# Reordering the projection phase's start-up: first layernorm, first row transposes, bias-row memsets and one activation load

A Trainium2 kernel in raw Bass, reviewed for correctness before it was run.

## The reference

~~~python
import numpy as np
import jax
import jax.numpy as jnp
def _softmax(x, axis=-1):
    return jax.nn.softmax(x, axis=axis)
def _gelu(x):
    return jax.nn.gelu(x, approximate=True)
def _silu(x):
    return jax.nn.silu(x)
def _sigmoid(x):
    return jax.nn.sigmoid(x)
def _layernorm(x, axis=-1, eps=1e-05):
    m = jnp.mean(x, axis=axis, keepdims=True)
    v = jnp.var(x, axis=axis, keepdims=True)
    return (x - m) / jnp.sqrt(v + eps)
def _scatter_add(tgt, idx, src, axis=0):
    return tgt.at[idx].add(src)
def _segment_sum(src, seg, n):
    return jax.ops.segment_sum(src, seg, n)
kernel_name = 'mk_flamingo_gated_d1_seqx_r4_0173ec'
def setup_inputs(seed: int=0):
    np.random.seed(seed)
    _w = jnp.asarray
    def _rec_inputs():
        import jax
        import jax.numpy as jnp
        _rk = jax.random.key(seed)
        x = 7.22e-05 + 1 * jax.random.normal(jax.random.fold_in(_rk, 1), (4, 512, 256), jnp.float32)
        _lenS = 512 - jax.random.randint(jax.random.fold_in(_rk, 7), (4,), 0, max(1, 512 // 4) + 1, jnp.int32)
        _lenS2 = 512 - jax.random.randint(jax.random.fold_in(_rk, 8), (4,), 0, max(1, 512 // 4) + 1, jnp.int32)
        _ctx_1024P = jax.random.normal(jax.random.fold_in(_rk, 11), (4, 16, 256), jnp.float32)
        _ctx_1024c = jax.random.dirichlet(jax.random.fold_in(_rk, 511), 0.3 * jnp.ones((16,), jnp.float32), (4, 512))
        _ctx_1024t = jnp.einsum('bsk,bkd->bsd', _ctx_1024c, _ctx_1024P)
        _ctx_1024t = _ctx_1024t * jax.lax.rsqrt(jnp.mean(jnp.square(_ctx_1024t)) + 1e-12) * 0.953939
        ctx_1024 = 4.13588e-05 + 0.999923 * (_ctx_1024t + 0.3 * jax.random.normal(jax.random.fold_in(_rk, 611), (4, 512, 256), jnp.float32))
        _g = jax.random.normal(jax.random.fold_in(_rk, 9001), (2, 1), jnp.float32)
        _g = jnp.sign(_g) * jnp.maximum(jnp.abs(_g), 1.0) + (_g == 0) * 1.0
        g_xattn = _g[0]
        g_ffn = _g[1]
        return (x, ctx_1024, g_xattn, g_ffn)
    x, ctx_1024, g_xattn, g_ffn = _rec_inputs()
    def _L0_xattn_setup():
        import jax, jax.numpy as jnp
        import numpy as np
        D_MODEL = 256
        NUM_HEADS = 16
        D_K = D_MODEL // NUM_HEADS
        def _split_heads(x):
            B, S, _ = x.shape
            return x.reshape(B, S, NUM_HEADS, D_K).transpose(0, 2, 1, 3)
        key = jax.random.key(seed)
        ks = jax.random.split(key, 11)
        B, S = (4, 512)
        s = 1.0 / np.sqrt(D_MODEL)
        return {'Q': jax.random.normal(ks[0], (B, S, D_MODEL), jnp.float32), 'K': jax.random.normal(ks[1], (B, S, D_MODEL), jnp.float32), 'V': jax.random.normal(ks[2], (B, S, D_MODEL), jnp.float32), 'Wq': jax.random.normal(ks[3], (D_MODEL, D_MODEL), jnp.float32) * s, 'bq': jax.random.normal(ks[4], (D_MODEL,), jnp.float32) * 0.01, 'Wk': jax.random.normal(ks[5], (D_MODEL, D_MODEL), jnp.float32) * s, 'bk': jax.random.normal(ks[6], (D_MODEL,), jnp.float32) * 0.01, 'Wv': jax.random.normal(ks[7], (D_MODEL, D_MODEL), jnp.float32) * s, 'bv': jax.random.normal(ks[8], (D_MODEL,), jnp.float32) * 0.01, 'Wo': jax.random.normal(ks[9], (D_MODEL, D_MODEL), jnp.float32) * s, 'bo': jax.random.normal(ks[10], (D_MODEL,), jnp.float32) * 0.01}
    _L0_xattn_all = _L0_xattn_setup()
    _L0_xattn_in = {k: v for k, v in _L0_xattn_all.items() if k in ('Wq', 'bq', 'Wk', 'bk', 'Wv', 'bv', 'Wo', 'bo')}
    del _L0_xattn_all
    def _L0_ffn_setup():
        import jax, jax.numpy as jnp
        import numpy as np
        E = 8
        TOPK = 2
        H = 256
        I = 256
        ISH = I * 2
        B, S = (2, 256)
        key = jax.random.key(seed)
        ks = jax.random.split(key, 7)
        s = 0.02
        return {'hidden_states': jax.random.normal(ks[0], (B, S, H), jnp.float32), 'w_router': jax.random.normal(ks[1], (H, E), jnp.float32) * s, 'fc1_w': jax.random.normal(ks[2], (E, H, 2 * I), jnp.float32) * s, 'fc2_w': jax.random.normal(ks[3], (E, I, H), jnp.float32) * s, 'gate_w': jax.random.normal(ks[4], (H, ISH), jnp.float32) * s, 'up_w': jax.random.normal(ks[5], (H, ISH), jnp.float32) * s, 'down_w': jax.random.normal(ks[6], (ISH, H), jnp.float32) * s}
    _L0_ffn_all = _L0_ffn_setup()
    _L0_ffn_in = {k: v for k, v in _L0_ffn_all.items() if k in ('w_router', 'fc1_w', 'fc2_w', 'gate_w', 'up_w', 'down_w')}
    del _L0_ffn_all
    return {'x': x, 'ctx_1024': ctx_1024, 'g_xattn': g_xattn, 'g_ffn': g_ffn, 'L0_xattn_Wq': _L0_xattn_in['Wq'], 'L0_xattn_bq': _L0_xattn_in['bq'], 'L0_xattn_Wk': _L0_xattn_in['Wk'], 'L0_xattn_bk': _L0_xattn_in['bk'], 'L0_xattn_Wv': _L0_xattn_in['Wv'], 'L0_xattn_bv': _L0_xattn_in['bv'], 'L0_xattn_Wo': _L0_xattn_in['Wo'], 'L0_xattn_bo': _L0_xattn_in['bo'], 'L0_ffn_w_router': _L0_ffn_in['w_router'], 'L0_ffn_fc1_w': _L0_ffn_in['fc1_w'], 'L0_ffn_fc2_w': _L0_ffn_in['fc2_w'], 'L0_ffn_gate_w': _L0_ffn_in['gate_w'], 'L0_ffn_up_w': _L0_ffn_in['up_w'], 'L0_ffn_down_w': _L0_ffn_in['down_w']}
def reference(x, ctx_1024, g_xattn, g_ffn, L0_xattn_Wq, L0_xattn_bq, L0_xattn_Wk, L0_xattn_bk, L0_xattn_Wv, L0_xattn_bv, L0_xattn_Wo, L0_xattn_bo, L0_ffn_w_router, L0_ffn_fc1_w, L0_ffn_fc2_w, L0_ffn_gate_w, L0_ffn_up_w, L0_ffn_down_w):
    import jax
    import jax.numpy as jnp
    def _L0_xattn_ref(Q, K, V, Wq, bq, Wk, bk, Wv, bv, Wo, bo):
        import jax, jax.numpy as jnp
        import numpy as np
        D_MODEL = 256
        NUM_HEADS = 16
        D_K = D_MODEL // NUM_HEADS
        def _split_heads(x):
            B, S, _ = x.shape
            return x.reshape(B, S, NUM_HEADS, D_K).transpose(0, 2, 1, 3)
        q = _split_heads(Q @ Wq.T + bq)
        k = _split_heads(K @ Wk.T + bk)
        v = _split_heads(V @ Wv.T + bv)
        scale = 1.0 / jnp.sqrt(jnp.asarray(D_K, jnp.float32))
        scores = jnp.einsum('bhqd,bhkd->bhqk', q, k) * scale
        attn = jax.nn.softmax(scores, axis=-1)
        ctx = jnp.einsum('bhqk,bhkd->bhqd', attn, v)
        B, H, S, Dk = ctx.shape
        ctx = ctx.transpose(0, 2, 1, 3).reshape(B, S, H * Dk)
        return ctx @ Wo.T + bo
    def _L0_ffn_ref(hidden_states, w_router, fc1_w, fc2_w, gate_w, up_w, down_w):
        import jax, jax.numpy as jnp
        import numpy as np
        E = 8
        TOPK = 2
        H = 256
        I = 256
        ISH = I * 2
        B, S = (2, 256)
        orig_shape = hidden_states.shape
        x = hidden_states.reshape(-1, orig_shape[-1])
        logits = x @ w_router
        top_logits, top_idx = jax.lax.top_k(logits, TOPK)
        scores = jax.nn.softmax(top_logits, axis=-1)
        flat_idx = top_idx.reshape(-1)
        sorted_idx = jnp.argsort(flat_idx)
        permuted = x[sorted_idx // TOPK]
        eid = flat_idx[sorted_idx]
        out_perm = jnp.zeros((permuted.shape[0], orig_shape[-1]), x.dtype)
        for e in range(E):
            m = (eid == e).astype(x.dtype)[:, None]
            h1 = permuted * m @ fc1_w[e]
            proj, gate = jnp.split(h1, 2, axis=-1)
            out_perm = out_perm + jax.nn.silu(proj) * gate @ fc2_w[e]
        unperm = jnp.zeros_like(out_perm).at[sorted_idx].set(out_perm)
        moe_out = (unperm.reshape(-1, TOPK, orig_shape[-1]) * scores[:, :, None]).sum(axis=1)
        moe_out = moe_out.reshape(orig_shape)
        shared = jax.nn.silu(hidden_states @ gate_w) * (hidden_states @ up_w) @ down_w
        return moe_out + shared
    x = x + jnp.tanh(g_xattn[0]) * _L0_xattn_ref(_layernorm(x, axis=-1), ctx_1024, ctx_1024, L0_xattn_Wq, L0_xattn_bq, L0_xattn_Wk, L0_xattn_bk, L0_xattn_Wv, L0_xattn_bv, L0_xattn_Wo, L0_xattn_bo)
    x = x + jnp.tanh(g_ffn[0]) * _L0_ffn_ref(_layernorm(x, axis=-1), L0_ffn_w_router, L0_ffn_fc1_w, L0_ffn_fc2_w, L0_ffn_gate_w, L0_ffn_up_w, L0_ffn_down_w)
    return x
_drawn_inputs = setup_inputs
def setup_inputs(seed=0):
    import zlib
    import numpy as np
    out = dict(_drawn_inputs(seed))
    spreads = {}
    factors = {'L0_xattn_bq': 8.0,
     'L0_xattn_bk': 8.0,
     'L0_xattn_bv': 8.0,
     'L0_xattn_bo': 7.774,
     'L0_ffn_w_router': 6.27,
     'L0_ffn_fc1_w': 5.414,
     'L0_ffn_fc2_w': 5.41,
     'L0_ffn_gate_w': 2.75,
     'L0_ffn_up_w': 2.721,
     'L0_ffn_down_w': 2.718}
    for name, (base, spread) in spreads.items():
        noise = np.random.default_rng([zlib.crc32(name.encode()), seed]).standard_normal(out[name].shape)
        drawn = base * np.exp(spread * noise) if base else spread * noise
        out[name] = jnp.asarray(drawn.astype(out[name].dtype))
    for name, factor in factors.items():
        out[name] = (out[name] * factor).astype(out[name].dtype)
    return out
~~~

## The kernel before

This version passed the check below.

Parts that the change does not touch are left out, as marked.

~~~python
from contextlib import ExitStack
import concourse.bass as bass
from concourse import mybir
P = 128
ALU = mybir.AluOpType
ACT = mybir.ActivationFunctionType
AX = mybir.AxisListType
F32 = mybir.dt.float32
BF16 = mybir.dt.bfloat16
U32 = mybir.dt.uint32
I32 = mybir.dt.int32
def flamingo_layer(nc, x, ctxT, g_xattn, g_ffn, WqT, bq, WkT, bk, WvT, bv, WoT, bo,
                   w_router, fc1_w, fc2_w, gate_w, up_w, down_w, out):
    B, S, D = x.shape
    H = 16
    DK = D // H
    T = B * S
    NT = T // P
    TB = S // P
    DC = D // P
    E = fc1_w.shape[0]
    I2 = fc1_w.shape[2]
    IE = I2 // 2
    ISH = gate_w.shape[1]
    IC = ISH // P
    G = 4
    NG = H // G
    GROUPS = B * NG
    TERMS = 6
    Q_PART = [0, 1, 2, 0, 1, 0]
    K_PART = [0, 0, 0, 1, 1, 2]
    KS = TERMS * DK
    KM = KS + 2
    VW = 2 * DK
    SLOTS = (2 * T + E * (P - 1)) // P
    UN = 3
    assert SLOTS % UN == 0
    PASSES = SLOTS // UN
    EPS = 1e-5
    q_scr = nc.dram_tensor("q_parts", (B, 3, D, S), BF16, kind="Internal").ap()
    k_scr = nc.dram_tensor("k_parts", (B, 3, D, S), BF16, kind="Internal").ap()
    v_scr = nc.dram_tensor("v_rows", (B, TB, P, H * VW), F32, kind="Internal").ap()
    slot_x = nc.dram_tensor("slot_x", (SLOTS * P, D), F32, kind="Internal").ap()
    slot_y = nc.dram_tensor("slot_y", (SLOTS * P, D), F32, kind="Internal").ap()
    with ExitStack() as stack:
        def sb(name, shape, dt=F32):
            return stack.enter_context(nc.sbuf_tensor(name, shape, dt))
        def sem(name):
            return stack.enter_context(nc.semaphore(name))
# ... lines 50 to 54 left out
        W = {n: sb(f"w_{n}", [P, DC, D]) for n in "qkvo"}
# ... lines 56 to 66 left out
        X = sb("X", [P, NT, D])
        CH = sb("CH", [P, NT, D])
        ZERO = sb("ZERO", [P, D])
# ... lines 70 to 78 left out
        PS = stack.enter_context(nc.psum_tensor("PS", [P, 8, 512], F32))
        fc1 = R3[:, :].rearrange("p (c e n) -> p c e n", c=DC, e=E)
        XN = R2[:, 0:2048].rearrange("p (s t d) -> p s t d", s=2, t=TB)
        XNT = R2[:, 2048:4096].rearrange("p (s c n) -> p s c n", s=2, c=DC)
        CT = R2[:, 4096:6144].rearrange("p (s c n) -> p s c n", s=2, c=DC)
        QF = R2[:, 6144:8192].rearrange("p (j n) -> p j n", j=4)
        VA = R3[:, 0:4096].rearrange("p (s t w) -> p s t w", s=2, t=TB)
        RQ = R3[:, 4096:5120].rearrange("p (j n) -> p j n", j=2)
        QP = R3[:, 5120:8192].bitcast(BF16).rearrange("p (j a n) -> p j a n", j=4, a=3)
        QS = [R1[:, 1024 * g:1024 * (g + 1)].bitcast(BF16).rearrange("p (h n) -> p h n", h=G) for g in range(NG)]
        KST = [R1[:, 4096 + 1024 * g:4096 + 1024 * (g + 1)].bitcast(BF16).rearrange("p (h n) -> p h n", h=G)
               for g in range(NG)]
        PT = R2[:, :].rearrange("p (k h n) -> p k h n", k=TB, h=G)
        VG = [R4[:, 512 * g:512 * (g + 1)].rearrange("p (k w) -> p k w", k=TB) for g in range(NG)]
        OT = [R4[:, 2048 + 512 * i:2048 + 512 * (i + 1)] for i in range(2)]
# ... lines 94 to 96 left out
        CTT = R2[:, 0:2048].rearrange("p (s c n) -> p s c n", s=2, c=DC)
        AO = R2[:, 2048:4096].rearrange("p (s n) -> p s n", s=4)
        H2T = R1[:, 0:4096].rearrange("p (c n) -> p c n", c=DC)
        SG = R2[:, 4096:5120].rearrange("p (s n) -> p s n", s=2)
        HS = R1[:, 4096:8192].rearrange("p (s c n) -> p s c n", s=2, c=IC)
        XG = R4[:, 0:768].rearrange("p (s d) -> p s d", s=UN)
        XGT = R4[:, 768:1536].rearrange("p (s d) -> p s d", s=UN)
        HE = R4[:, 1536:2304].rearrange("p (s d) -> p s d", s=UN)
        HET = R4[:, 2304:3072].rearrange("p (s d) -> p s d", s=UN)
        SE = R2[:, 5120:5888].rearrange("p (s d) -> p s d", s=UN)
        YE = R2[:, 5888:6656].rearrange("p (s d) -> p s d", s=UN)
        NGA = 8
        GA = R3[:, 0:2 * NGA * D].rearrange("p (s k d) -> p s k d", s=NGA, k=2)
        FO = R3[:, 4096:4096 + NGA * D].rearrange("p (s d) -> p s d", s=NGA)
        LG = sb("LG", [P, NT, E])
# ... lines 112 to 117 left out
        OH = sb("OH", [P, 3, NT, E])
        CU = sb("CU", [P, 2, NT, E])
# ... lines 120 to 129 left out
        w_in = {n: sem(f"w_in_{n}") for n in ("q", "k", "v", "o", "router", "shared", "fc1", "fc2", "small")}
        x_in = sems("x_in", B)
        ct_in = sems("ct_in", 2)
        const_ready, consts = sem("const_ready"), sem("consts")
        scaled = sem("scaled")
        ln_stats, ln_mv, ln_ve, ln_rstd = sem("ln_stats"), sem("ln_mv"), sem("ln_ve"), sem("ln_rstd")
        xn_ready, xt_done, xnt_ready = sem("xn_ready"), sem("xt_done"), sem("xnt_ready")
        qk_done, v_done = sem("qk_done"), sem("v_done")
        qf_ready, q1_ready, qr_ready, q2_ready, q3_ready = (sem(n) for n in ("qf_ready", "q1_ready", "qr_ready", "q2_ready", "q3_ready"))
        qp_out, va_out = sems("qp_out", 4), sems("va_out", 2)
        va_ready = sem("va_ready")
        va_ones = sem("va_ones")
        ld_group = sems("ld_group", NG)
        kones = sem("kones")
        smax_done, max_ready = sem("smax_done"), sem("max_ready")
        mt_done, m1_ready, m2_ready = sem("mt_done"), sem("m1_ready"), sem("m2_ready")
# ... lines 146 to 156 left out
        y_out = sems("y_out", UN)
        ga_in = sems("ga_in", 2 * NGA)
        fo1, fo_ready = sem("fo1"), sem("fo_ready")
        fo_out = sems("fo_out", NGA)
        block = stack.enter_context(nc.Block())
        def wait(eng, s, n):
            if not isinstance(n, int) or n > 0:
                eng.wait_ge(s, n)
        def over_slots(eng, step):
            for it in range(2):
                for u in range(UN):
                    step(it, u, it == 0, False)
            with eng.Fori(2, PASSES - 1) as it:
                for u in range(UN):
                    step(it, u, False, False)
            for u in range(UN):
                step(PASSES - 1, u, False, True)
        EARLY = 4 * G
        def smax_schedule(i, kt):
            s = 4 * i + 6 + kt
            return s if s < GROUPS * G else None
        OUT_AT = TB + 1
        M2_AT = 2 * TB + 2
        BE = B - 1
        COMBINED = (0, 1, 1, 2)
        AHEAD = 2
        ROUTE_DIFF = 2 * NT + 2
        ROUTE_OH = ROUTE_DIFF + 3
        ROUTE_POS = ROUTE_OH + 27
        ROUTE_EID = ROUTE_POS + 3
        @block.sync
        def _(sp):
            sp.dma_start(W["v"][:, :, :], WvT.rearrange("(c p) n -> p c n", p=P)).then_inc(w_in["v"], 16)
            sp.dma_start(W["k"][:, :, :], WkT.rearrange("(c p) n -> p c n", p=P)).then_inc(w_in["k"], 16)
            sp.dma_start(W["q"][:, :, :], WqT.rearrange("(c p) n -> p c n", p=P)).then_inc(w_in["q"], 16)
            sp.dma_start(CT[:, 1, :, :], ctxT[:, S:2 * S].rearrange("(c p) n -> p c n", p=P)).then_inc(ct_in[1], 16)
            for b in range(2, B):
                sp.dma_start(X[:, b * TB:(b + 1) * TB, :], x[b].rearrange("(t p) d -> p t d", p=P)).then_inc(x_in[b], 16)
            sp.dma_start(W["o"][:, :, :], WoT.rearrange("(c p) n -> p c n", p=P)).then_inc(w_in["o"], 16)
            def store_parts(b):
                sp.wait_ge(va_ready, TB * (b + 1))
                sp.dma_start(v_scr[b].rearrange("t p w -> p t w"), VA[:, b % 2, :, :]).then_inc(va_out[b % 2], 16)
                for j in range(4):
                    dst = k_scr if j < 2 else q_scr
                    sp.wait_ge(q1_ready, 4 * b + j + 1)
                    sp.wait_ge(q3_ready, 4 * b + j + 1)
                    sp.dma_start(dst[b, :, (j % 2) * P:(j % 2 + 1) * P, :].rearrange("a p n -> p a n"), QP[:, j, :, :])\
                      .then_inc(qp_out[j], 16)
            def parts_stored(b):
                for j in range(4):
                    sp.wait_ge(qp_out[j], 16 * (b + 1))
                sp.wait_ge(va_out[b % 2], 16 * (b // 2 + 1))
            def load_group(i):
                b, g = divmod(i, NG)
                if i >= NG:
                    sp.wait_ge(pv_done, TB * (i - NG + 1))
                rows = slice(g * G * DK, (g + 1) * G * DK)
                for t in range(TERMS):
                    sp.dma_start(QS[g][t * DK:(t + 1) * DK, :, :],
                                 q_scr[b, Q_PART[t], rows, :].rearrange("(h d) n -> d h n", h=G)).then_inc(ld_group[g], 16)
                    sp.dma_start(KST[g][t * DK:(t + 1) * DK, :, :],
                                 k_scr[b, K_PART[t], rows, :].rearrange("(h d) n -> d h n", h=G)).then_inc(ld_group[g], 16)
                sp.dma_start(VG[g][:, :, :], v_scr[b, :, :, g * G * VW:(g + 1) * G * VW].rearrange("t p w -> p t w"))\
                  .then_inc(ld_group[g], 16)
            def load_max(i):
                for part, s in ((0, m1_ready), (1, m2_ready)):
                    sp.wait_ge(s, i + 1)
                    sp.dma_start(QS[i % NG][KS + part:KS + part + 1, :, :].rearrange("p h n -> p (h n)"),
                                 mparts[:, i % 2, part, :]).then_inc(m_in[i % 2], 16)
            store_parts(0)
            parts_stored(0)
# ... lines 228 to 260 left out
            def slot_dmas(it, u, first, last):
                j = it * UN + u
                if not last:
                    sp.wait_ge(xg_t, j + 1)
                    sp.dma_start(XG[:, u, :], slot_x[bass.ds((j + UN) * P, P), :]).then_inc(xg_in[u], 16)
                if not (first and u == 0):
                    before_u = (u - 1) % UN
                    sp.wait_ge(y_ready, j)
                    sp.dma_start(slot_y[bass.ds((j - 1) * P, P), :], YE[:, before_u, :]).then_inc(y_out[before_u], 16)
            over_slots(sp, slot_dmas)
            sp.wait_ge(y_ready, SLOTS)
            sp.dma_start(slot_y[(SLOTS - 1) * P:SLOTS * P, :], YE[:, UN - 1, :]).then_inc(y_out[UN - 1], 16)
            for t in range(NT):
                b, q = divmod(t, TB)
                sp.wait_ge(fo_ready, t + 1)
                sp.dma_start(out[b, q * P:(q + 1) * P, :], FO[:, t % NGA, :]).then_inc(fo_out[t % NGA], 16)
            for n in range(NGA):
                sp.wait_ge(fo_out[n], 16 * (NT // NGA))
        @block.gpsimd
        def _(pool):
            nc.gpsimd.memset(ident[:, :], 0.0).then_inc(const_ready, 1)
            nc.gpsimd.memset(before[:, :], 1.0).then_inc(const_ready, 1)
            nc.gpsimd.memset(ones[:, :], 1.0).then_inc(consts, 1)
            nc.gpsimd.memset(minus_half[:, :], -0.5).then_inc(consts, 1)
            nc.gpsimd.memset(ZERO[:, :], 0.0).then_inc(zero_ready, 1)
            pool.wait_ge(const_ready, 2)
            nc.gpsimd.affine_select(out=ident[:, :], in_=ident[:, :], compare_op=ALU.not_equal, fill=1.0, base=0,
                                    pattern=[[-1, P]], channel_multiplier=1).then_inc(consts, 1)
            nc.gpsimd.affine_select(out=before[:, :], in_=before[:, :], compare_op=ALU.is_gt, fill=0.0, base=0,
                                    pattern=[[1, P]], channel_multiplier=-1).then_inc(consts, 1)
            nc.gpsimd.iota(io8[:, :], [[1, E]], base=0, channel_multiplier=0,
                           allow_small_or_imprecise_dtypes=True).then_inc(consts, 1)
            nc.gpsimd.iota(io16[:, :], [[P, NT]], base=0, channel_multiplier=0,
                           allow_small_or_imprecise_dtypes=True).then_inc(consts, 1)
            nc.gpsimd.iota(io40[:, :], [[1, SLOTS]], base=0, channel_multiplier=0,
                           allow_small_or_imprecise_dtypes=True).then_inc(consts, 1)
            nc.gpsimd.memset(VA[:, :, :, :], 1.0).then_inc(va_ones, 1)
            for g in range(NG):
                pool.wait_ge(kones, g) if g else pool.wait_ge(va_ones, 1)
                nc.gpsimd.memset(KST[g][KS:KM, :, :], 1.0).then_inc(kones, 1)
            pool.wait_ge(kones, NG)
            for b in range(B):
                pool.wait_ge(ln_ve, b + 1)
                sl = slice(b * TB, (b + 1) * TB)
                nc.gpsimd.tensor_tensor(rstd[:, sl], var_eps[:, sl], minus_half[:, sl], ALU.pow).then_inc(ln_rstd, 1)
            for b in range(B):
                pool.wait_ge(ln_ve, B + b + 1)
                sl = slice(b * TB, (b + 1) * TB)
                nc.gpsimd.tensor_tensor(rstd[:, sl], var_eps[:, sl], minus_half[:, sl], ALU.pow).then_inc(ln_rstd, 1)
            pool.wait_ge(dve_route, ROUTE_POS)
            pool.wait_ge(zero_out, 16)
            for t in range(NT):
                for k in range(2):
                    nc.gpsimd.indirect_dma_start(slot_x, bass.IndirectOffsetOnAxis(ap=pos[:, k, t:t + 1], axis=0),
                                                 CH[:, t, :], None).then_inc(scattered, 16)
            for u in range(UN):
                pool.wait_ge(y_out[u], 16 * (SLOTS // UN))
            for t in range(NT):
                for k in range(2):
                    if t >= NGA:
                        pool.wait_ge(fo_ready, t - NGA + 1)
                    nc.gpsimd.indirect_dma_start(GA[:, t % NGA, k, :], None, slot_y,
                                                 bass.IndirectOffsetOnAxis(ap=pos[:, k, t:t + 1], axis=0))\
                        .then_inc(ga_in[2 * (t % NGA) + k], 16)
        @block.scalar
        def _(act):
            act.dma_start(X[:, 0:TB, :], x[0].rearrange("(t p) d -> p t d", p=P)).then_inc(x_in[0], 16)
            act.dma_start(CT[:, 0, :, :], ctxT[:, 0:S].rearrange("(c p) n -> p c n", p=P)).then_inc(ct_in[0], 16)
            act.dma_start(X[:, TB:2 * TB, :], x[1].rearrange("(t p) d -> p t d", p=P)).then_inc(x_in[1], 16)
            for n, (t_, src) in enumerate(((bias_qk[:, 0, :], bq), (bias_qk[:, 1, :], bk))):
                act.dma_start(t_, src).then_inc(w_in["small"], 16)
            for t_, src in ((bv_row, bv), (bo_row, bo)):
                act.dma_start(t_[:, :], src.partition_broadcast(P)).then_inc(w_in["small"], 16)
            for n, src in enumerate((g_xattn, g_ffn)):
                act.dma_start(gates[:, n:n + 1], src.partition_broadcast(P)).then_inc(w_in["small"], 16)
            act.wait_ge(w_in["small"], 96)
            nc.scalar.activation(tg[:, :], gates[:, :], ACT.Tanh).then_inc(scaled, 1)
            nc.scalar.activation(bias_sc[:, 0, :], bias_qk[:, 0, :], ACT.Copy, scale=0.25).then_inc(scaled, 1)
            nc.scalar.activation(bias_sc[:, 1, :], bias_qk[:, 1, :], ACT.Copy).then_inc(scaled, 1)
            act.wait_ge(scaled, 3)
            def xnt_first(b):
                act.wait_ge(xt_done, 2 * b + 1)
                if b >= 2:
                    act.wait_ge(qk_done, 4 * (b - 1))
                nc.scalar.copy(XNT[:, b % 2, 0, :], PS[:, 0, :]).then_inc(xnt_ready, 1)
            xnt_first(0)
            for b in range(B):
                for j in range(4):
                    if j == 2 and b + 1 < B:
                        xnt_first(b + 1)
                    act.wait_ge(qk_done, 4 * b + j + 1)
                    if j == 1 and b + 2 < B:
                        act.wait_ge(v_done, 2 * (b + 1))
                        act.dma_start(CT[:, b % 2, :, :], ctxT[:, (b + 2) * S:(b + 3) * S]
                                      .rearrange("(c p) n -> p c n", p=P)).then_inc(ct_in[b % 2], 16)
                    if b:
                        act.wait_ge(qr_ready, 4 * (b - 1) + j + 1)
                    bias = bias_sc[:, 1 - j // 2, j % 2:j % 2 + 1]
                    scale = 1.0 if j < 2 else 0.25
                    nc.scalar.activation(QF[:, j, :], PS[:, 2 + j % 2, :], ACT.Identity, bias=bias, scale=scale).then_inc(qf_ready, 1)
                    if b:
                        act.wait_ge(qp_out[j], 16 * b)
                    nc.scalar.activation(QP[:, j, 0, :], PS[:, 2 + j % 2, :], ACT.Identity, bias=bias, scale=scale).then_inc(q1_ready, 1)
            def m_first(i):
                act.wait_ge(mt_done, i + 1)
                if i >= 2:
                    act.wait_ge(m_in[i % 2], 32 * (i // 2))
                nc.scalar.copy(mparts[:, i % 2, 0, :], PS[0:G * TB, 7, 0:P]).then_inc(m1_ready, 1)
            def out_copy(i):
                act.wait_ge(pv_done, TB * (i + 1))
                if i >= 2:
                    act.wait_ge(ot_t, i - 1)
                nc.scalar.copy(OT[i % 2], PS[:, 6, :]).then_inc(ot_ready, 1)
            for i in range(GROUPS):
                if i == 0:
                    m_first(0)
                for kt in range(TB):
                    for j in range(G):
                        act.wait_ge(st_done, G * (TB * i + kt) + j + 1)
                        if i:
                            act.wait_ge(pv_done, TB * (i - 1) + kt + 1)
                        nc.scalar.activation(PT[:, kt, j, :], PS[:, j, :], ACT.Exp).then_inc(exp_done, 1)
                        if j == 2 and kt == 0 and i:
                            out_copy(i - 1)
                        if j == 2 and kt == 2 and i + 1 < GROUPS:
                            m_first(i + 1)
            out_copy(GROUPS - 1)
# ... lines 388 to 417 left out
            def slot_acts(it, u, first, last):
# ... lines 419 to 422 left out
                nc.scalar.activation(SE[:, u, :], PS[:, 1 + u, 0:IE], ACT.Silu).then_inc(se_ready, 1)
                if not (last and u == UN - 1):
                    act.wait_ge(xg_t, j + 2)
                    nc.scalar.copy(XGT[:, (u + 1) % UN, :], PS[:, 0, 0:D]).then_inc(xgt_ready, 1)
                act.wait_ge(he_t, j + 1)
                nc.scalar.copy(HET[:, u, :], PS[:, 4, 0:IE]).then_inc(het_ready, 1)
            over_slots(act, slot_acts)
            for b in range(BE, B):
                for c in range(IC):
                    silu(b, c)
        @block.vector
        def _(dve):
            def layernorm(b, n0):
                sl = slice(b * TB, (b + 1) * TB)
                for t in range(TB):
                    nc.vector.bn_stats(stats[:, b * TB + t, :], X[:, b * TB + t, :]).then_inc(ln_stats, 1)
                dve.wait_ge(ln_stats, 4 * (n0 + b + 1))
                for t in range(TB):
                    nc.vector.bn_aggr(mv[:, b * TB + t, :], stats[:, b * TB + t, :]).then_inc(ln_mv, 1)
                dve.wait_ge(ln_mv, 4 * (n0 + b + 1))
                nc.vector.tensor_scalar(var_eps[:, sl], mv[:, sl, 1], EPS, None, ALU.add).then_inc(ln_ve, 1)
            def normalise(b, n0, dst, ready):
                dve.wait_ge(ln_rstd, n0 + b + 1)
                for t in range(TB):
                    tt = b * TB + t
                    nc.vector.tensor_scalar(dst(t), X[:, tt, :], mv[:, tt, 0:1], rstd[:, tt:tt + 1],
                                            ALU.subtract, ALU.mult).then_inc(ready, 1)
            def one_max(n):
                s, qt = divmod(n, TB)
                i, j = divmod(s, G)
                dve.wait_ge(smax_done, n + 1)
                if n % 16 == 0 and i >= 2:
                    dve.wait_ge(mt_done, i - 1)
                nc.vector.tensor_reduce(nmax[:, i % 2, j * TB + qt:j * TB + qt + 1], PS[:, 4 + n % 2, :], AX.X,
                                        ALU.max, negate=True).then_inc(max_ready, 1)
            early = iter(range(EARLY))
            def early_max(b):
                if b >= 2:
                    n = next(early, None)
                    if n is not None:
                        one_max(n)
            for b in range(2):
                dve.wait_ge(x_in[b], 16)
                layernorm(b, 0)
            normalise(0, 0, lambda t: XN[:, 0, t, :], xn_ready)
            dve.wait_ge(w_in["small"], 96)
            dve.wait_ge(va_ones, 1)
            dve.wait_ge(xt_done, 2)
            nc.vector.tensor_copy(XNT[:, 0, 1, :], PS[:, 1, :]).then_inc(xnt_ready, 1)
            for b in range(B):
                s = b % 2
                if b + 1 < B:
                    if b:
                        dve.wait_ge(xt_done, 2 * b)
                    normalise(b + 1, 0, lambda t: XN[:, (b + 1) % 2, t, :], xn_ready)
                if b >= 2:
                    dve.wait_ge(va_out[s], 16 * (b // 2))
                for t in range(TB):
                    dve.wait_ge(v_done, 2 * b + t // 2 + 1)
                    nc.vector.tensor_tensor(
                        VA[:, s, t, :].rearrange("p (h w) -> p h w", w=VW)[:, :, 0:DK],
                        PS[:, 6 + t // 2, (t % 2) * D:(t % 2 + 1) * D].rearrange("p (h w) -> p h w", w=DK),
                        bv_row[:, :].rearrange("p (h w) -> p h w", w=DK), ALU.add).then_inc(va_ready, 1)
                    early_max(b)
                for j in range(4):
                    n = 4 * b + j
                    dve.wait_ge(qf_ready, n + 1)
                    dve.wait_ge(q1_ready, n + 1)
                    if n >= 2:
                        dve.wait_ge(q3_ready, n - 1)
                    nc.vector.tensor_tensor(RQ[:, n % 2, :], QF[:, j, :], QP[:, j, 0, :], ALU.subtract).then_inc(qr_ready, 1)
                    dve.wait_ge(qr_ready, n + 1)
                    if b:
                        dve.wait_ge(qp_out[j], 16 * b)
                    nc.vector.tensor_copy(QP[:, j, 1, :], RQ[:, n % 2, :]).then_inc(q2_ready, 1)
                    early_max(b)
                    dve.wait_ge(q2_ready, n + 1)
                    nc.vector.tensor_tensor(QP[:, j, 2, :], RQ[:, n % 2, :], QP[:, j, 1, :], ALU.subtract).then_inc(q3_ready, 1)
                    if j == 1 and b + 1 < B:
                        dve.wait_ge(xt_done, 2 * b + 4)
                        if b >= 1:
                            dve.wait_ge(qk_done, 4 * b)
                        nc.vector.tensor_copy(XNT[:, (b + 1) % 2, 1, :], PS[:, 1, :]).then_inc(xnt_ready, 1)
                if b + 2 < B:
                    dve.wait_ge(x_in[b + 2], 16)
                    layernorm(b + 2, 0)
            def head_max(s):
                for qt in range(TB):
                    one_max(TB * s + qt)
            def m_second(i):
                dve.wait_ge(m1_ready, i + 1)
                nc.vector.tensor_tensor(mparts[:, i % 2, 1, :], PS[0:G * TB, 7, 0:P], mparts[:, i % 2, 0, :],
                                        ALU.subtract).then_inc(m2_ready, 1)
            def denominators(i):
                dve.wait_ge(ot_t, i + 1)
                if i >= 2:
                    dve.wait_ge(ctx_ready, TB * (i - 1))
                o = PS[:, 7, :].rearrange("p (q h w) -> p q h w", q=TB, h=G)
                nc.vector.reciprocal(rden[:, i % 2, :, :], o[:, :, :, DK]).then_inc(rden_ready, 1)
            def head_out(i, qt):
                b, g = divmod(i, NG)
                dve.wait_ge(rden_ready, i + 1)
                o = PS[:, 7, qt * P:(qt + 1) * P].rearrange("p (h w) -> p h w", h=G)
# ... lines 526 to 534 left out
            for i in range(GROUPS):
                for kt in range(TB):
                    s = smax_schedule(i, kt)
                    for qt in range(TB):
                        if s is not None:
                            one_max(TB * s + qt)
                        if i:
# ... lines 542 to 544 left out
                            elif 0 < n <= TB:
                                head_out(i - 1, n - 1)
                        if TB * kt + qt == M2_AT and i + 1 < GROUPS:
                            m_second(i + 1)
            denominators(GROUPS - 1)
# ... lines 550 to 558 left out
            def residual(b):
# ... lines 560 to 572 left out
                dve.wait_ge(x1_ready, 2 * b + 2)
                layernorm(b, B)
            def h2t_second(b):
                dve.wait_ge(h2_t, 2 * b + 2)
# ... lines 577 to 594 left out
            for b in range(B):
                ctt_second(b)
                if b:
                    normalise(b - 1, B, lambda t: CH[:, (b - 1) * TB + t, :], h2_ready)
                residual(b)
                if b:
                    h2t_second(b - 1)
                    if b < B - 1:
                        logits(b - 1)
            normalise(B - 1, B, lambda t: CH[:, (B - 1) * TB + t, :], h2_ready)
            logits(B - 2)
            for c in range(AHEAD):
# ... lines 607 to 686 left out
            def slot_products(it, u, first, last):
# ... lines 688 to 693 left out
                elif not first:
                    slot_result(it - 1, UN - 1, isinstance(it, int) and it == 1)
            over_slots(dve, slot_products)
            slot_result(PASSES - 1, UN - 1, False)
# ... lines 698 to 712 left out
                for _ in range(tiles):
                    combine(next(done))
            for h in range(2):
                shared_out(B - 1, h)
                combine(next(done))
            for t in done:
                combine(t)
        @block.tensor
        def _(pe):
            mm = nc.tensor.matmul
            pe.wait_ge(consts, 3)
            def rows_transpose(b):
                for c in range(DC):
                    pe.wait_ge(xn_ready, TB * (b + 1))
                    if b:
                        pe.wait_ge(xnt_ready, 2 * b)
                    for t in range(TB):
                        last = nc.tensor.transpose(PS[:, c, t * P:(t + 1) * P], XN[:, b % 2, t, c * P:(c + 1) * P], ident[:, :])
                    last.then_inc(xt_done, 1)
            def scores_for_max(n):
                s, qt = divmod(n, TB)
                i, j = divmod(s, G)
                b, g = divmod(i, NG)
                if j == 0 and qt == 0:
                    pe.wait_ge(ld_group[g], 16 * (2 * TERMS + 1) * (b + 1))
                if n >= 2:
                    pe.wait_ge(max_ready, n - 1)
                mm(PS[:, 4 + n % 2, :], QS[g][0:KS, j, qt * P:(qt + 1) * P], KST[g][0:KS, j, :],
                   start=True, stop=True).then_inc(smax_done, 1)
            early = iter(range(EARLY))
            def early_scores(b):
                if b >= 2:
                    n = next(early, None)
                    if n is not None:
                        scores_for_max(n)
            rows_transpose(0)
            for b in range(B):
                s = b % 2
                pe.wait_ge(w_in["v"], 16)
                pe.wait_ge(ct_in[s], 16 * (b // 2 + 1))
                for t in range(TB):
                    if b:
                        pe.wait_ge(va_ready, TB * b)
                    for c in range(DC):
                        last = mm(PS[:, 6 + t // 2, (t % 2) * D:(t % 2 + 1) * D], CT[:, s, c, t * P:(t + 1) * P],
                                  W["v"][:, c, :], start=(c == 0), stop=(c == DC - 1))
                    if t % 2:
                        last.then_inc(v_done, 1)
                    early_scores(b)
                for j in range(4):
                    n = 4 * b + j
                    if j == 2:
                        if b + 1 < B:
                            rows_transpose(b + 1)
                        pe.wait_ge(xnt_ready, 2 * (b + 1))
                    if n >= 2:
                        pe.wait_ge(q1_ready, n - 1)
                    pe.wait_ge(w_in["k" if j < 2 else "q"], 16)
                    w, src = (W["k"], CT) if j < 2 else (W["q"], XNT)
                    for c in range(DC):
                        last = mm(PS[:, 2 + j % 2, :], w[:, c, (j % 2) * P:(j % 2 + 1) * P], src[:, s, c, :],
                                  start=(c == 0), stop=(c == DC - 1))
                    last.then_inc(qk_done, 1)
                    early_scores(b)
            def max_transpose(i):
                pe.wait_ge(max_ready, TB * G * (i + 1))
                if i == 0:
                    pe.wait_ge(va_ready, TB * B)
                if i >= 2:
                    pe.wait_ge(ctx_ready, TB * (i - 1))
                nc.tensor.transpose(PS[0:G * TB, 7, 0:P], nmax[:, i % 2, :], ident[:, :]).then_inc(mt_done, 1)
            def values(i, kt):
                g = i % NG
                pe.wait_ge(exp_done, G * (TB * i + kt + 1))
                if kt == 0 and i:
                    pe.wait_ge(ot_ready, i)
                if kt == 0 and i == 0:
                    pe.wait_ge(va_ready, TB * B)
                for j in range(G):
                    last = mm(PS[32 * j:32 * j + VW, 6, :], VG[g][:, kt, j * VW:(j + 1) * VW], PT[:, kt, j, :],
                              start=(kt == 0), stop=(kt == TB - 1), tile_position=(0, 32 * j))
                last.then_inc(pv_done, 1)
            def out_transpose(i):
                pe.wait_ge(ot_ready, i + 1)
                pe.wait_ge(m2_ready, min(i + 2, GROUPS))
                wait(pe, ctx_ready, TB * i)
                for qt in range(TB):
# ... lines 800 to 807 left out
            for i in range(GROUPS):
                b, g = divmod(i, NG)
                pe.wait_ge(m_in[i % 2], 32 * (i // 2 + 1))
                if i < NG:
                    pe.wait_ge(kones, g + 1)
                def scores(kt, j):
                    n = G * (TB * i + kt) + j
                    if n >= G:
                        pe.wait_ge(exp_done, n - G + 1)
                    mm(PS[:, j, :], KST[g][0:KM, j, kt * P:(kt + 1) * P], QS[g][0:KM, j, :],
                       start=True, stop=True).then_inc(st_done, 1)
                for kt in range(TB):
                    s = smax_schedule(i, kt)
                    mx = [lambda n=TB * s + qt: scores_for_max(n) for qt in range(TB)] if s is not None else \
                        [lambda: None] * TB
                    scores(kt, 0)
                    scores(kt, 1)
# ... lines 825 to 829 left out
                    elif i:
                        values(i - 1, TB - 1)
                    if kt == 1 and i:
                        out_transpose(i - 1)
                    mx[2]()
                    if kt == 2 and i + 1 < GROUPS:
                        max_transpose(i + 1)
                    scores(kt, 3)
# ... lines 838 to 840 left out
            def ctx_transpose(b):
                for c in range(DC):
                    pe.wait_ge(ctx_ready, TB * NG * (b + 1))
                    if b == 0:
                        pe.wait_ge(exp_done, G * TB * GROUPS)
                    else:
                        pe.wait_ge(ctt_ready, 2 * b)
                    for t in range(TB):
# ... lines 849 to 930 left out
            def transpose_rows(it, u, first):
                pe.wait_ge(xg_in[u], (it + 1) * 16)
                if not (first and u == 0):
                    pe.wait_ge(xgt_ready, it * UN + u)
                for c in range(DC):
# ... lines 936 to 946 left out
            def slot_matmuls(it, u, first, last):
# ... lines 948 to 955 left out
                last_mm.then_inc(h1_done, 1)
                if not (last and u == UN - 1):
                    pe.reg_load(expert[(u + 1) % UN], eid[0:1, bass.ds(j + 1, 1)])
                if u < UN - 1:
# ... lines 960 to 964 left out
                elif not first:
                    second_product(it - 1, UN - 1, isinstance(it, int) and it == 1)
                pe.wait_ge(he_ready, j + 1)
                if not (first and u == 0):
                    pe.wait_ge(het_ready, j)
                for c in range(IE // P):
# ... lines 971 to 983 left out
_INS = ['x', 'ctx_1024T', 'g_xattn', 'g_ffn', 'WqT', 'bq', 'WkT', 'bk', 'WvT', 'bv', 'WoT', 'bo',
        'w_router', 'fc1_w', 'fc2_w', 'gate_w', 'up_w', 'down_w']
def kernel(**inputs):
# ... lines 987 to 990 left out
    B, S, D = a['x'].shape
# ... lines 992 to 996 left out
    for n in 'qkvo':
        b = a[f'L0_xattn_b{n}']
        laid += [a[f'L0_xattn_W{n}'].T, b.reshape(-1, P).T if n in 'qk' else b]
    laid += [a[f'L0_ffn_{n}'] for n in ('w_router', 'fc1_w', 'fc2_w', 'gate_w', 'up_w', 'down_w')]
    nc = _bacc.Bacc("TRN2", target_bir_lowering=False, num_devices=1)
    arrays, args = {}, []
    for name, v in zip(_INS, laid):
        v = _np.ascontiguousarray(v)
        arrays[f"in_{name}_dram"] = v
        args.append(nc.dram_tensor(f"in_{name}_dram", v.shape, mybir.dt.from_np(v.dtype), kind="ExternalInput").ap())
    args.append(nc.dram_tensor("out_dram", (B, S, D), F32, kind="ExternalOutput").ap())
# ... lines 1008 to 1011 left out
~~~

## The change

The aim is to let the tensor engine start on the context projections before the first layernorm has finished. V and the first half of K depend only on `CT` and the weights, so the row transposes of batch 0, their PSUM evacuations and the layernorm of batch 1 move into step `j == 1` of batch 0. The load of `x[1]` moves from the scalar queue to the sync queue. On GpSimd the four `pow` instructions that produce `rstd` now run before the memsets of the ones rows in `KST`, which are not needed until attention begins.

~~~diff
--- before.py
+++ after.py
@@ -188,8 +188,9 @@
         def _(sp):
             sp.dma_start(W["v"][:, :, :], WvT.rearrange("(c p) n -> p c n", p=P)).then_inc(w_in["v"], 16)
             sp.dma_start(W["k"][:, :, :], WkT.rearrange("(c p) n -> p c n", p=P)).then_inc(w_in["k"], 16)
             sp.dma_start(W["q"][:, :, :], WqT.rearrange("(c p) n -> p c n", p=P)).then_inc(w_in["q"], 16)
+            sp.dma_start(X[:, TB:2 * TB, :], x[1].rearrange("(t p) d -> p t d", p=P)).then_inc(x_in[1], 16)
             sp.dma_start(CT[:, 1, :, :], ctxT[:, S:2 * S].rearrange("(c p) n -> p c n", p=P)).then_inc(ct_in[1], 16)
             for b in range(2, B):
                 sp.dma_start(X[:, b * TB:(b + 1) * TB, :], x[b].rearrange("(t p) d -> p t d", p=P)).then_inc(x_in[b], 16)
             sp.dma_start(W["o"][:, :, :], WoT.rearrange("(c p) n -> p c n", p=P)).then_inc(w_in["o"], 16)
@@ -294,16 +295,17 @@
                            allow_small_or_imprecise_dtypes=True).then_inc(consts, 1)
             nc.gpsimd.iota(io40[:, :], [[1, SLOTS]], base=0, channel_multiplier=0,
                            allow_small_or_imprecise_dtypes=True).then_inc(consts, 1)
             nc.gpsimd.memset(VA[:, :, :, :], 1.0).then_inc(va_ones, 1)
-            for g in range(NG):
-                pool.wait_ge(kones, g) if g else pool.wait_ge(va_ones, 1)
-                nc.gpsimd.memset(KST[g][KS:KM, :, :], 1.0).then_inc(kones, 1)
-            pool.wait_ge(kones, NG)
+            pool.wait_ge(va_ones, 1)
             for b in range(B):
                 pool.wait_ge(ln_ve, b + 1)
                 sl = slice(b * TB, (b + 1) * TB)
                 nc.gpsimd.tensor_tensor(rstd[:, sl], var_eps[:, sl], minus_half[:, sl], ALU.pow).then_inc(ln_rstd, 1)
+            for g in range(NG):
+                pool.wait_ge(kones, g) if g else pool.wait_ge(ln_rstd, B)
+                nc.gpsimd.memset(KST[g][KS:KM, :, :], 1.0).then_inc(kones, 1)
+            pool.wait_ge(kones, NG)
             for b in range(B):
                 pool.wait_ge(ln_ve, B + b + 1)
                 sl = slice(b * TB, (b + 1) * TB)
                 nc.gpsimd.tensor_tensor(rstd[:, sl], var_eps[:, sl], minus_half[:, sl], ALU.pow).then_inc(ln_rstd, 1)
@@ -325,9 +327,8 @@
         @block.scalar
         def _(act):
             act.dma_start(X[:, 0:TB, :], x[0].rearrange("(t p) d -> p t d", p=P)).then_inc(x_in[0], 16)
             act.dma_start(CT[:, 0, :, :], ctxT[:, 0:S].rearrange("(c p) n -> p c n", p=P)).then_inc(ct_in[0], 16)
-            act.dma_start(X[:, TB:2 * TB, :], x[1].rearrange("(t p) d -> p t d", p=P)).then_inc(x_in[1], 16)
             for n, (t_, src) in enumerate(((bias_qk[:, 0, :], bq), (bias_qk[:, 1, :], bk))):
                 act.dma_start(t_, src).then_inc(w_in["small"], 16)
             for t_, src in ((bv_row, bv), (bo_row, bo)):
                 act.dma_start(t_[:, :], src.partition_broadcast(P)).then_inc(w_in["small"], 16)
@@ -342,11 +343,12 @@
                 act.wait_ge(xt_done, 2 * b + 1)
                 if b >= 2:
                     act.wait_ge(qk_done, 4 * (b - 1))
                 nc.scalar.copy(XNT[:, b % 2, 0, :], PS[:, 0, :]).then_inc(xnt_ready, 1)
-            xnt_first(0)
             for b in range(B):
                 for j in range(4):
+                    if j == 1 and b == 0:
+                        xnt_first(0)
                     if j == 2 and b + 1 < B:
                         xnt_first(b + 1)
                     act.wait_ge(qk_done, 4 * b + j + 1)
                     if j == 1 and b + 2 < B:
@@ -460,21 +462,16 @@
                 if b >= 2:
                     n = next(early, None)
                     if n is not None:
                         one_max(n)
-            for b in range(2):
-                dve.wait_ge(x_in[b], 16)
-                layernorm(b, 0)
-            normalise(0, 0, lambda t: XN[:, 0, t, :], xn_ready)
+            dve.wait_ge(x_in[0], 16)
+            layernorm(0, 0)
             dve.wait_ge(w_in["small"], 96)
             dve.wait_ge(va_ones, 1)
-            dve.wait_ge(xt_done, 2)
-            nc.vector.tensor_copy(XNT[:, 0, 1, :], PS[:, 1, :]).then_inc(xnt_ready, 1)
             for b in range(B):
                 s = b % 2
-                if b + 1 < B:
-                    if b:
-                        dve.wait_ge(xt_done, 2 * b)
+                if 0 < b < B - 1:
+                    dve.wait_ge(xt_done, 2 * b)
                     normalise(b + 1, 0, lambda t: XN[:, (b + 1) % 2, t, :], xn_ready)
                 if b >= 2:
                     dve.wait_ge(va_out[s], 16 * (b // 2))
                 for t in range(TB):
@@ -483,10 +480,18 @@
                         VA[:, s, t, :].rearrange("p (h w) -> p h w", w=VW)[:, :, 0:DK],
                         PS[:, 6 + t // 2, (t % 2) * D:(t % 2 + 1) * D].rearrange("p (h w) -> p h w", w=DK),
                         bv_row[:, :].rearrange("p (h w) -> p h w", w=DK), ALU.add).then_inc(va_ready, 1)
                     early_max(b)
+                if b == 0:
+                    normalise(0, 0, lambda t: XN[:, 0, t, :], xn_ready)
                 for j in range(4):
                     n = 4 * b + j
+                    if j == 1 and b == 0:
+                        dve.wait_ge(x_in[1], 16)
+                        layernorm(1, 0)
+                        dve.wait_ge(xt_done, 2)
+                        nc.vector.tensor_copy(XNT[:, 0, 1, :], PS[:, 1, :]).then_inc(xnt_ready, 1)
+                        normalise(1, 0, lambda t: XN[:, 1, t, :], xn_ready)
                     dve.wait_ge(qf_ready, n + 1)
                     dve.wait_ge(q1_ready, n + 1)
                     if n >= 2:
                         dve.wait_ge(q3_ready, n - 1)
@@ -744,9 +749,8 @@
                 if b >= 2:
                     n = next(early, None)
                     if n is not None:
                         scores_for_max(n)
-            rows_transpose(0)
             for b in range(B):
                 s = b % 2
                 pe.wait_ge(w_in["v"], 16)
                 pe.wait_ge(ct_in[s], 16 * (b // 2 + 1))
@@ -760,8 +764,10 @@
                         last.then_inc(v_done, 1)
                     early_scores(b)
                 for j in range(4):
                     n = 4 * b + j
+                    if j == 1 and b == 0:
+                        rows_transpose(0)
                     if j == 2:
                         if b + 1 < B:
                             rows_transpose(b + 1)
                         pe.wait_ge(xnt_ready, 2 * (b + 1))
~~~

## The check

The check is the build for the chip, then a run in the instruction-level simulator with its race detector on. The run must end, and the outputs must be finite and agree with the reference within bounds. The ways it can end:

A. it passes
B. a data race: two accesses to the same memory (SBUF, PSUM or DRAM) that nothing orders, a PSUM bank conflict among them
C. a semaphore race: a wait that different increments can meet, or an increment or clear that is not ordered with a wait and can change what the wait sees
D. deadlock or hang: instructions wait on each other for ever, whether the build finds the cycle, the simulator stops, or the run times out
E. NaN or inf turns up in an output or on the way
F. wrong values: finite, but they differ from the reference by more than the check allows
G. a read of memory that was never written or still holds another tile's data, or an access out of bounds
H. the build refuses the kernel: no space, an operand or instruction that the hardware rules do not allow, or a check of the builder such as low-precision accumulation
I. the chip stops the program with an error

## The review, before the run

**Order in batch 0, all engines (deadlock).**
- PE runs V (`v_done` 2), then j=0 into bank 2 (`qk_done` 1). At j=1 `rows_transpose(0)` waits for `xn_ready` 4, then comes the K matmul into bank 3.
- DVE runs `layernorm(0, 0)`, four V adds on `v_done` 1 and 2, then `normalise(0)` on `ln_rstd` 1. None of these needs the transposes, so `xn_ready` reaches 4.
- DVE j=0 needs `qf_ready` 1 from ACT, which needs only `qk_done` 1. ACT no longer runs `xnt_first(0)` before that, so no cycle forms.
- DVE j=1 needs `x_in[1]`, `xt_done` 2 and `ln_rstd` 2. PE delivers `xt_done` 2 before its j=1 matmul, and Pool delivers `ln_rstd` 2 after `ln_ve` 2.
- ACT j=1 needs `xt_done` 1, then `qk_done` 2.
- PE j=2 `rows_transpose(1)` needs `xn_ready` 8 and `xnt_ready` 2. Both DVE increments are issued before DVE blocks on `qf_ready` 2.
- DVE's closing `xt_done` 4 in j=1 then follows. Every wait has a producer that does not depend on it.

**Counts.**
- `layernorm` still runs in order 0, 1, 2, 3, so `4 * (n0 + b + 1)` and `ln_ve` match.
- `xn_ready` reaches 4, 8, 12 and 16. The guard `0 < b < B - 1` gives batches 2 and 3, with batches 0 and 1 written explicitly.
- `x_in[1]` has one increment of 16; the old load is removed.

**`xnt_ready`, shared by ACT and DVE.** ACT's increment for batch 1 needs `xt_done` 3. PE issues that only after its own wait for `xnt_ready` 2, so a wrong pair cannot satisfy the wait.

**PSUM.**
- ACT reads bank 0 after `xt_done` 1 while PE may write bank 1. DVE reads bank 1 after `xt_done` 2 while PE writes bank 3.
- Banks 0 and 1 are rewritten only after `pe.wait_ge(xnt_ready, 2 * b)`. Bank 2 is rewritten after `q1_ready` 1, and banks 6 and 7 after `va_ready`.
- No two engines share a bank unordered, which is the rule on the Trainium skill's PSUM page.

**`XN` and `XNT`.** `normalise(1)` is the first write of `XN[:, 1]`. `normalise(2)` overwrites `XN[:, 0]` after `xt_done` 2, and `normalise(3)` overwrites `XN[:, 1]` after `xt_done` 4. The reuse of `XNT[:, 0]` waits for `qk_done` 4 on both ACT and DVE.

**GpSimd and `KST`: least trust.**
- Formerly `ln_rstd` implied that the ones rows were written. Now the memsets start after `ln_rstd` 4, which needs `layernorm(3, 0)` at the end of batch 1.
- They can therefore run beside `load_group` DMAs and the early `scores_for_max` matmuls. Those touch partitions 0 to 95 (`[0:KS]`, KS = 96); the memset touches 96 and 97. The bytes are disjoint.
- `load_max` writes rows 96 and 97 of `QS`, in the other half of `R1`.
- The only reader shown is `scores` with `[0:KM]`, guarded by `pe.wait_ge(kones, g + 1)` for the first four groups.
- Part of the sync program is not shown. Even a wait on `kones` after `store_parts(0)` would not close a cycle, since batch 1 needs only the first stores.

**`minus_half` before `pow`.** `pool.wait_ge(va_ones, 1)` stays ahead of the first `pow`, and the `VA` memset follows the `minus_half` memset. The Trainium skill's GPSIMD page warns that consecutive Pool instructions are no barrier across cores. Here there is a wait, and each core reads its own partitions.

**`rstd`.** The `pow` instructions write separate column slices. The second set waits for `ln_ve` B+b+1, after every first-phase `normalise` on DVE.

**`VA`, `bv_row`, `ident`.** DVE keeps its waits for `va_ones` and `w_in["small"]` before the V adds. PE keeps `consts` 3.

**Same-engine reads on DVE.** The `ln_stats` and `ln_mv` waits travel with `layernorm`, so `mv` is complete before it is used.

**Numerics, shapes and dtypes.** The same instructions run on the same operands. There are no new tiles, access patterns or semaphores.

Chances: A 93%, B 2.5%, C 1.5%, D 1.5%, E 0.2%, F 0.5%, G 0.4%, H 0.3%, I 0.1%.

Forecast: A.

## The result

The version passed the check.

## An earlier try

An earlier version of this change failed with a data race:

~~~text
RaceCondition: Single-core race (core 0)
READ(minus_half) without proper synchronization with prior op WRITE(minus_half) which is Pool instruction #8, but this READ is only synchronized with Pool instructions through #6.
Prior Instruction I-578 :  PL Memset out=[dt.float32@minus_half_set:[[16, 128], [1, 16]]] mode=Const constant=3204448256  update:S[consts]++1
Current Instruction I-590 :  PL TensorTensor wait:S[ln_ve]>=1 out=[dt.float32@rstd_set:[[16, 128], [1, 4]]] in=[dt.float32@var_eps_set:[[16, 128], [1, 4]], dt.float32@minus_half_set:[[16, 128], [1, 4]]] op=AluOpType.pow  update:S[ln_rstd]++1
~~~

From that version to this one:

~~~diff
--- before.py
+++ after.py
@@ -290,18 +290,19 @@
             nc.gpsimd.affine_select(out=before[:, :], in_=before[:, :], compare_op=ALU.is_gt, fill=0.0, base=0,
                                     pattern=[[1, P]], channel_multiplier=-1).then_inc(consts, 1)
             nc.gpsimd.iota(io8[:, :], [[1, E]], base=0, channel_multiplier=0,
                            allow_small_or_imprecise_dtypes=True).then_inc(consts, 1)
             nc.gpsimd.iota(io16[:, :], [[P, NT]], base=0, channel_multiplier=0,
                            allow_small_or_imprecise_dtypes=True).then_inc(consts, 1)
             nc.gpsimd.iota(io40[:, :], [[1, SLOTS]], base=0, channel_multiplier=0,
                            allow_small_or_imprecise_dtypes=True).then_inc(consts, 1)
             nc.gpsimd.memset(VA[:, :, :, :], 1.0).then_inc(va_ones, 1)
+            pool.wait_ge(va_ones, 1)
             for b in range(B):
                 pool.wait_ge(ln_ve, b + 1)
                 sl = slice(b * TB, (b + 1) * TB)
                 nc.gpsimd.tensor_tensor(rstd[:, sl], var_eps[:, sl], minus_half[:, sl], ALU.pow).then_inc(ln_rstd, 1)
             for g in range(NG):
                 pool.wait_ge(kones, g) if g else pool.wait_ge(ln_rstd, B)
                 nc.gpsimd.memset(KST[g][KS:KM, :, :], 1.0).then_inc(kones, 1)
             pool.wait_ge(kones, NG)
             for b in range(B):
~~~

## Which parts matter

Each of these was run through the same check:

- the change without its part at lines 298 to 306 (from `for g in range(NG):`) of the kernel before: passed the check
- the change without its part at lines 346 to 476 (from `xnt_first(0)`) of the kernel before: failed with a data race ("RaceCondition: Single-core race (core 0) / READ(stats) without proper synchronization with prior op WRITE(stats) which is DVE instruction #39, but this READ is only synchronized with DVE instructions through #37. / Prior Instruction I-2002 : DVE BNStats wait:S[x_in1]>=16 out=[dt.float32@stats_set+24:[[96, 128], [1, 6]]] in=[dt.float32@X_set+1024:[[4096, 128], [1, 256]]]  update:S[ln_stats]++1")
- the change without its part at lines 487 to 489 (from `for j in range(4):`) of the kernel before: deadlocked ("DeadlockException: Deadlock detected! / simulate(): machine quiescent with 37 timeline(s) still parked — deadlock: /   core 0 I-1973: parked on SemWait { wait: SyncWait { sync_type: semaphore, id: 127, ant_name: Some("qf_ready"), wait_mode: sem_ge_imm, wait_value: Some(2), wait_reg: None }, receive_overhead_ns: 11 }")

## Why

**`minus_half` before the first `pow`.** This is the place an earlier try broke. There the loop of `pow` instructions moved ahead of the `KST` memsets, and the `va_ones` wait that had stood in the memset loop was dropped. After `const_ready`, the first `pow` then waited only on `ln_ve`. The detector reported the read of `minus_half` as ordered after Pool "through #6", while the memset is "#8".

The gap of two fits the code. `ones` and then `minus_half` follow `before`, and `pool.wait_ge(const_ready, 2)` covers only `ident` and `before`. Program order on the same engine did not count as ordering.

The passing version adds `pool.wait_ge(va_ones, 1)` before the loop. The `VA` memset comes after the `minus_half` memset in Pool's code, so its completion covers it. That line is the whole repair.

**Where `normalise(0, ...)` stands on DVE.** It sits between the V adds and the `j` loop. The run without the DVE part at lines 487 to 489 has no `normalise(0)` at all, and it shows the cycle that forms when DVE reaches `dve.wait_ge(qf_ready, n + 1)` at j=1 without having issued it. By the code, placing it after that wait would close the same cycle (not run). In that run:
- PE stands in `rows_transpose(0)`, ahead of its j=1 matmul, waiting for `xn_ready` 4.
- ACT stands in `xnt_first(0)`, ahead of its `qk_done` 2 wait, waiting for `xt_done` 1 from PE.
- DVE stands at `qf_ready` 2, and its first `normalise` in that version, `normalise(2)`, lies behind that wait, at the head of b=1.

So DVE waits for ACT, ACT for PE, and PE for DVE. The printed line, `qf_ready` with wait value 2, fits this.

With the part in place, DVE issues `normalise(0)` after the V adds. In j=1 it issues `layernorm(1, 0)`, the `XNT` copy and `normalise(1)` before it blocks on `qf_ready` 2. Apart from DVE's own counts, these wait on `x_in[1]`, `xt_done` 2 and `ln_rstd` 2, which the sync queue's load, PE and Pool deliver without that later work.

**One `layernorm(b, 0)` per batch.** Its waits are absolute: `dve.wait_ge(ln_stats, 4 * (n0 + b + 1))`. In the run without the part at lines 346 to 476, the old prologue stays and `layernorm(1, 0)` runs twice. Counting DVE instructions in that version:
- two layernorms, 18;
- `normalise(0)`, 22;
- the copy, 23;
- `normalise(1)`, 27;
- four V adds, 31;
- the second `normalise(0)`, 35;
- j=0, three more, 38.

Number 39 is the first `bn_stats` of the second `layernorm(1, 0)`, the instruction named. The wait for 8 was already met by the first call, so the repeated `bn_aggr` had nothing holding it. "Through #37" fits the `q2_ready` wait in j=0.

**PSUM banks 0 and 1, and `xnt_ready`.** `rows_transpose(1)` waits `pe.wait_ge(xnt_ready, 2 * b)`, so both evacuations of batch 0 finish before either bank is rewritten. ACT's copy for batch 1 needs `xt_done` 3, which comes after that wait, so its increment cannot stand in for DVE's. Without this wait nothing shown would order the rewrite of bank 0 after ACT's copy (not run).

**`KST` ones rows.** They are now written after `ln_rstd` 4. The shown reader of rows 96 and 97 of `KST`, `scores`, stands behind a wait on `kones` in the first four groups (`pe.wait_ge(kones, g + 1)`), and later groups follow those on PE. The `load_group` DMAs and the early maxima touch rows 0 to 95. The run without the Pool reordering also passed, so that part is not needed for correctness.

**Not settled.** No run moves ACT's `xnt_first(0)` alone; the code suggests either place would end. Parts of the sync and tensor programs are left out above. No timing is shown, so any gain in speed is open.

## On a chip

The pass says nothing about speed on a chip, and no chip run is shown. The Trainium skill's GPSIMD page says consecutive Pool instructions do not hold the Q7 cores together and that an instruction completes only when all eight have finished. By that account the `va_ones` wait should cover the `minus_half` memset on silicon too, but this is an inference from the page and the code.

## The review in hindsight

The forecast was right. The step that decided it was walking batch 0 engine by engine and finding that "None of these needs the transposes, so `xn_ready` reaches 4"; the run without the DVE part deadlocks exactly when that supply is removed. The count "`layernorm` still runs in order 0, 1, 2, 3" also closed the race that appears when `layernorm(1, 0)` is called from two places.

It also closed the point on which the earlier try failed, by noting that `pool.wait_ge(va_ones, 1)` "stays ahead of the first `pow`".

The ranking is open to question. The review gave least trust to the `KST` memsets and listed `minus_half` among the later checks. That check was right, since it rests on the wait. Its added ground, "each core reads its own partitions", concerns the chip; the earlier try shows that it does not satisfy the detector without a wait. The old code showed the hazard: the sole `va_ones` wait on Pool sat inside the loop being moved.

## What to carry to other kernels

When a block of instructions is moved on one engine, list every wait inside it and ask which later instruction relied on that wait, including for constants written earlier by the same engine; the race detector does not accept program order there. When work moves into a loop step, check that no engine blocks there on a wait whose producer still needs something that this engine issues later. With absolute semaphore thresholds, check that each producer call still runs once for each threshold, because a second call with the same threshold finds its wait already met.
